# A change to a kernel

A Trainium2 kernel in raw Bass. Each change is traced through the code before it is run; then its result is given, and at the end why.

## The inputs

From the reference program:

~~~python
kernel_name = 'mk_decoder_preln_d1_seqx_r8_06d996'
~~~

The reference program's inputs, by name, type and shape:

~~~text
x: float32 [4, 256, 256]
ctx_1024: float32 [4, 256, 128]
L0_attn_Wq: float32 [256, 256]
L0_attn_Wk: float32 [256, 256]
L0_attn_Wv: float32 [256, 256]
L0_attn_Wo: float32 [256, 256]
L0_xattn_Wq: float32 [128, 128]
L0_xattn_bq: float32 [128]
L0_xattn_Wk: float32 [128, 128]
L0_xattn_bk: float32 [128]
L0_ffn_router_w: float32 [256, 64]
L0_ffn_router_bias: float32 [64]
L0_ffn_wg: float32 [64, 256, 64]
L0_ffn_wu: float32 [64, 256, 64]
L0_ffn_wd: float32 [64, 64, 256]
L0_ffn_swg: float32 [2, 256, 256]
L0_ffn_swu: float32 [2, 256, 256]
L0_ffn_swd: float32 [2, 256, 256]
~~~

## The kernel

This version passes the check below. Parts that the changes do not touch are left out, as marked.

~~~python
from contextlib import ExitStack
import concourse.bass as bass
from concourse import mybir
P = 128
ALU = mybir.AluOpType
ACT = mybir.ActivationFunctionType
F32 = mybir.dt.float32
BF16 = mybir.dt.bfloat16
I32 = mybir.dt.int32
U32 = mybir.dt.uint32
AX = mybir.AxisListType
HEADS = 16
EPS = 1e-5
MASKED = -1e30
TOP = 4
PARTS = 6
MISC_BANKS = 4
GROUP = 8
Y_SLOTS = 4
PT_SLOTS = 8
ROW_SLOTS = 4
SKIPPED = 8192
def stage_order(batches):
    order = [("ln1_stats", 0), ("ln1_apply", 0), ("x_weights",)]
    last = batches - 1
    for k in range(batches + 2):
        if k <= last:
            order += [("x_turn", k), ("qk", k, 0), ("qk", k, 1), ("v", k)]
            if k < last:
                order += [("ln1_stats", k + 1), ("ln1_apply", k + 1)]
        if 1 <= k <= last + 1:
            order += [("m_turn", k - 1), ("ctx_turn", k - 1), ("ctx_qk", k - 1)]
        if k <= last:
            order += [("stack", k, t, x, half) for t in range(2) for x in range(2) for half in range(2)]
        fill = {}
        if k >= 2:
            fill = {0: [("o_back", k - 2, 0), ("o_back", k - 2, 1)], 2: [("o_turn", k - 2)], 4: [("wo", k - 2), ("ln2_stats", k - 2)],
                    6: [("ln2_apply", k - 2), ("ln2_turn", k - 2)], 8: [("xattn", k - 2), ("ln3_stats", k - 2)],
                    10: [("ln3_apply", k - 2), ("ln3_turn", k - 2)], 12: [("router", k - 2)], 14: [("choose", k - 2)]}
        if 1 <= k <= last + 1:
            fill.setdefault(1, []).append(("energy", k - 1))
            fill.setdefault(7, []).append(("att_turn", k - 1))
        if k == last + 2:
            fill[1] = [("sh_up", 0)]
            fill[3] = [("sh_up", 1)]
            fill[5] = [("sh_up", 2)]
            fill[7] = [("sh_up", 3)]
            fill[9] = [("sh_down", 0), ("sh_down", 1)]
            fill[11] = [("sh_down", 2)]
            fill[13] = [("sh_down", 3)]
        for h in range(HEADS):
            if k <= last:
                order.append(("scores", k, h))
            if 1 <= k <= last + 1:
                order.append(("probs", k - 1, h))
                if h % 2 == 1:
                    order.append(("causal", k - 1, h // 2))
                if h % 4 == 1 and h > 4:
                    order.append(("pv", k - 1, h // 4 - 1))
            order += fill.get(h, [])
        if k <= last:
            order.append(("m_parts", k))
        if 1 <= k <= last + 1:
            order.append(("pv", k - 1, HEADS // 4 - 1))
    order += [("rank",), ("sh_up", 4), ("starts",), ("sh_up", 5), ("tiles",), ("positions",)]
    order += [("sh_up", 6), ("sh_up", 7)] + [("sh_down", T) for T in range(4, 8)]
    return order
IN_MISC = ("x_weights", "x_turn", "qk", "v", "m_turn", "ctx_turn", "ctx_qk", "stack", "energy", "att_turn",
           "o_back", "o_turn", "wo", "ln2_turn", "xattn", "ln3_turn", "router", "pv", "sh_down", "rank", "starts", "tiles")
def decoder_layer(nc, x, ctx, wq, wk, wv, wo, xwq, xbq, xwk, xbk, rw, rb, wg, wu, wd, swg, swu, swd, out):
    B, S, D = x.shape
    C = ctx.shape[2]
    E, _, F = wg.shape
    SH, _, HS = swg.shape
    DK = D // HEADS
    N = B * S
    NT = N // P
    TB = S // P
    DC = D // P
    HC = SH * HS // P
    PAIRS = N * TOP
    MAX_TILES = -(-(PAIRS // P + E) // GROUP) * GROUP
    MIN_LAST = (PAIRS // P - 1) // GROUP
    MAX_LAST = MAX_TILES // GROUP - 1
    ROW = D + 2
    SCALE = float(DK) ** -0.5
    assert TB == 2 and DC == 2 and C == P and HEADS * DK == D and F * 2 == P and D == 2 * P and HC == 4
    ORDER = stage_order(B)
    MISC = {s: i for i, s in enumerate([s for s in ORDER if s[0] in IN_MISC])}
    with ExitStack() as stack:
        def sb(name, shape, dt=F32):
            return stack.enter_context(nc.sbuf_tensor("sb_" + name, shape, dt))
        def sem(name):
            return stack.enter_context(nc.semaphore(name))
        def bank(name):
            return stack.enter_context(nc.psum_tensor("ps_" + name, [P, 512], F32))
# ... lines 97 to 99 left out
        rows_dram = nc.dram_tensor("rows_scratch", (PAIRS + P, ROW), F32, kind="Internal").ap()
        y_dram = nc.dram_tensor("y_scratch", (PAIRS, D), F32, kind="Internal").ap()
        shared_region = sb("attention_or_down", [P, E * D])
        at = [0]
        def part(words):
            at[0] += words
            return shared_region[:, at[0] - words:at[0]]
        stacks = [part(2 * HEADS * S // 2).bitcast(BF16).rearrange("p (x h t) -> p x h t", x=2, h=HEADS) for _ in range(2)]
        pt = part(PT_SLOTS * 3 * P).rearrange("p (s c) -> p s c", s=PT_SLOTS)
        stk = [part(HEADS * PARTS * DK).bitcast(BF16).rearrange("p (x h r d) -> p x h r d", x=2, h=HEADS, r=PARTS)
               for _ in range(2)]
        v_ones = [part(TB * HEADS * 32).rearrange("p (t h j) -> p t h j", t=TB, h=HEADS) for _ in range(2)]
# ... lines 112 to 120 left out
        flat = sb("flat", [P, NT, D])
# ... lines 122 to 124 left out
        row_out = rows_or_at[:, :].rearrange("p (s r) -> p s r", s=ROW_SLOTS)
# ... lines 126 to 135 left out
        ctx_qk = early[:, 1536:2048].rearrange("p (x t) -> p x t", x=2)
# ... lines 137 to 146 left out
        ident = sb("ident", [P, P])
        ident_b = sb("ident_b", [P, P], BF16)
        mask_b = sb("mask_b", [P, 2, P], BF16)
        before_b = sb("before_b", [P, P], BF16)
        ones_b = sb("ones_b", [P, P], BF16)
        ones = sb("ones", [P, P])
        before = sb("before", [E, E])
        upto = sb("upto", [E, E])
        iota_e = sb("iota_e", [P, E])
        iota_t = sb("iota_t", [P, MAX_TILES])
        iota_p = sb("iota_p", [P, 1])
        neg_half = sb("neg_half", [P, 2])
        pair_info = sb("pair_info", [P, NT * TOP, 2])
# ... lines 160 to 220 left out
        rows_filled = sem("rows_filled")
        row_sent = [sem(f"row_sent{i}") for i in range(ROW_SLOTS)]
# ... lines 223 to 228 left out
        def misc_take(eng, s):
            i = MISC[s]
            if i >= MISC_BANKS:
                eng.wait_ge(misc_free[i % MISC_BANKS], i // MISC_BANKS)
            return misc[i % MISC_BANKS]
        def misc_wait(eng, s):
            i = MISC[s]
            eng.wait_ge(misc_full[i % MISC_BANKS], i // MISC_BANKS + 1)
            return misc[i % MISC_BANKS]
        def full(s):
            return misc_full[MISC[s] % MISC_BANKS]
        def free(s):
            return misc_free[MISC[s] % MISC_BANKS]
        def as_bf16(b):
            return b[:, :].bitcast(BF16)
        def key_blocks(blocks, h):
            v = blocks.rearrange("p (a c) -> p a c", a=3)
            return (v[:, 1::-1, :], v[:, 2, :]) if h % 2 == 0 else (v[:, 1:3, :], v[:, 0, :])
        block = stack.enter_context(nc.Block())
        NG = HEADS // 4
        @block.sync
        def _(sp):
# ... lines 251 to 258 left out
            sp.dma_start(x_bias[:, 1:2], xbk.rearrange("(p o) -> p o", o=1)).then_inc(xb_in, 16)
            sp.dma_start(w_o[:, :, :], wo.rearrange("(c p) n -> p c n", p=P)).then_inc(wo_in, 16)
            sp.dma_start(r_w[:, :, :], rw.rearrange("(c p) n -> p c n", p=P)).then_inc(r_in, 16)
            sp.dma_start(r_bias[:, :], rb.rearrange("(o e) -> o e", o=1).broadcast_to([P, E])).then_inc(r_in, 16)
# ... lines 263 to 267 left out
            def load_experts(n):
                nonlocal loads
                for e0, i, w in late[loads:loads + n]:
                    sp.dma_start(gate_up[:, e0:e0 + 8, i, :], w[e0:e0 + 8].rearrange("e (p c) f -> p e (c f)", p=P)).then_inc(gu_in, 16)
                loads += n
# ... lines 273 to 283 left out
            sp.wait_ge(ln1_ok, 2 * B)
            sp.dma_start(rows_dram[PAIRS:PAIRS + P, :], flat[:, :, :].rearrange("p t d -> p (t d)")[:, 0:ROW]).then_inc(tail_in, 16)
            for e0 in range(0, E, 16):
                sp.dma_start(down_w[:, e0:e0 + 16, :], wd[e0:e0 + 16].rearrange("e f n -> f e n")).then_inc(dw_in, 16)
            for i in range(ROW_SLOTS):
                sp.wait_ge(row_sent[i], 16 * NT * TOP // ROW_SLOTS)
            sp.wait_ge(tail_in, 16)
            sp.wait_ge(tiles_ok, 1)
            sp.wait_ge(down_done, NT)
            last = nc.sync.value_load(tile_i[0:1, 2 * MAX_TILES:2 * MAX_TILES + 1], min_val=MIN_LAST, max_val=MAX_LAST)
            groups = last + 1
            def load_rows(j, i):
                first = nc.sync.value_load(tile_i[0:1, bass.ds(i + MAX_TILES, 1)], min_val=0, max_val=PAIRS)
                if not isinstance(i, int):
                    sp.wait_ge(turned, i - GROUP + 1)
                    sp.wait_ge(pair_here, i - GROUP + 1)
                sp.dma_start(row_in[:, j, :], rows_dram[bass.ds(first, P), :]).then_inc(row_here[j], 16)
# ... lines 301 to 305 left out
            for j in range(Y_SLOTS):
                sp.wait_ge(y_sent[j], groups * (16 * GROUP // Y_SLOTS))
            for T in range(NT):
                sp.dma_start(y_back[:, T, :, :], y_dram[T * P * TOP:(T + 1) * P * TOP, :].rearrange("(p k) n -> p k n", k=TOP)) \
                    .then_inc(y_loaded[T], 16)
            for T in range(NT):
                sp.wait_ge(sum_ok, T + 1)
                b, t = divmod(T, TB)
                sp.dma_start(out[b, t * P:(t + 1) * P, :], xres[:, T, :]).then_inc(stored, 16)
            sp.wait_ge(stored, 16 * NT)
        @block.tensor
        def _(pe):
            def turn(dst, src, idm, s, last):
                ins = pe.transpose(dst, src, idm)
                if last:
                    ins.then_inc(full(s), 1)
            def turn_feat(s, src):
                b = misc_take(pe, s)
                for c in range(DC):
                    for t in range(TB):
                        turn(b[:, (c * TB + t) * P:(c * TB + t + 1) * P], src[:, t, c * P:(c + 1) * P], ident[:, :], s,
                             c == DC - 1 and t == TB - 1)
            pe.wait_ge(consts, 1)
            for s in ORDER:
                stage, a = s[0], s[1:]
                if stage == "x_weights":
                    pe.wait_ge(xw_in, 32)
                    b = misc_take(pe, s)
                    for i in range(2):
                        turn(b[:, i * P:(i + 1) * P], x_w[:, i, :], ident[:, :], s, i == 1)
                elif stage == "x_turn":
                    pe.wait_ge(ln1_ok, a[0] + 1)
                    turn_feat(s, flat[:, a[0] * TB:(a[0] + 1) * TB, :])
                elif stage == "qk":
                    k, t = a
                    if k == 0 and t == 0:
# ... lines 342 to 347 left out
                elif stage == "v":
                    b = misc_take(pe, s)
                    for t in range(TB):
                        for c in range(DC):
                            ins = pe.matmul(b[:, t * D:(t + 1) * D], x_t[:, c, t * P:(t + 1) * P], w_qkv[:, c, 2 * D:3 * D],
                                            start=c == 0, stop=c == DC - 1)
                    ins.then_inc(full(s), 1)
                elif stage == "stack":
                    k, t, xx, half = a
                    pe.wait_ge(stk_ok, 2 * k + t + 1)
                    pe.wait_ge(stk3_ok, 2 * k + t + 1)
                    b = as_bf16(misc_take(pe, s))
                    for i in range(8):
                        ins = pe.transpose(b[0:PARTS * DK, i * P:(i + 1) * P],
                                           stk[t][:, xx, half * 8 + i, :, :].rearrange("p r d -> p (r d)"), ident_b[:, :])
                    ins.then_inc(full(s), 1)
                elif stage == "scores":
                    k, h = a
                    n = k * HEADS + h
# ... lines 367 to 369 left out
                    if n >= 2:
                        pe.wait_ge(scores_used, n - 1)
                    sq, b = stacks[k % 2], score_banks[n % 2]
                    R = PARTS * DK
                    pe.matmul(b[:, 0:2 * P], sq[0:R, 0, h, P:2 * P], sq[0:R, 1, h, :], start=True, stop=False, skip_group_check=True)
                    pe.matmul(b[:, 2 * P:3 * P], sq[0:R, 0, h, 0:P], sq[0:R, 1, h, 0:P], start=False, stop=False, skip_group_check=True)
                    pe.matmul(b[:, P:3 * P], ident_b[:, :], mask_b[:, :, :].rearrange("p a b -> p (a b)"),
                              start=False, stop=True, skip_group_check=True).then_inc(scores_full, 1)
                elif stage == "m_turn":
                    k, = a
                    pe.wait_ge(m_part_ok, k + 1)
                    b = as_bf16(misc_take(pe, s))
                    for t in range(TB):
                        turn(b[0:3 * HEADS, t * P:(t + 1) * P], m_part[:, t, :, :].rearrange("p r h -> p (r h)"), ident_b[:, :], s, t == 1)
                elif stage == "probs":
                    k, h = a
# ... lines 386 to 391 left out
                    R = PARTS * DK + 3
# ... lines 393 to 472 left out
                elif stage == "router":
# ... lines 474 to 478 left out
                    for t in range(TB):
                        T = k * TB + t
# ... lines 481 to 500 left out
                elif stage == "sh_down":
                    T, = a
# ... lines 503 to 518 left out
                elif stage == "starts":
# ... lines 520 to 525 left out
                    pe.matmul(b[0:E, 1:2], before[:, :], cnt[:, 0:1], start=True, stop=True)
                    pe.matmul(b[:, 64:64 + E], wide[:, 0, :], before[:, :], start=True, stop=True).then_inc(full(s), 1)
                elif stage == "tiles":
                    pe.wait_ge(span_ok, 2)
                    b = misc_take(pe, s)
                    M = MAX_TILES
                    pe.matmul(b[:, 0:M], ones[0:E, :], in_tile[:, 0, :], start=True, stop=True)
                    pe.matmul(b[:, M:2 * M], wide[:, 1, :], in_tile[:, 1, :], start=True, stop=True)
                    pe.matmul(b[:, 2 * M:3 * M], wide[:, 2, :], in_tile[:, 1, :], start=True, stop=True)
                    pe.matmul(b[:, 3 * M:3 * M + 1], ones[0:E, :], cnt[:, 1:2], start=True, stop=True).then_inc(full(s), 1)
            pe.wait_ge(tiles_ok, 1)
            for i in range(MISC_BANKS):
# ... lines 538 to 545 left out
            def read_expert(j, i):
                nc.tensor.reg_load(expert[j], tile_i[0:1, bass.ds(i, 1)])
            def expert_of(j):
                return nc.tensor.snap(expert[j], min_val=0, max_val=E - 1)
            def turn_rows(q, j, i):
                pe.wait_ge(row_here[j], q * 16 + 16)
                rows = row_in[:, j, 0:D].rearrange("p (m c) -> p c m", c=DC)
                pe.transpose(xt_b[j % 2][:, 0:P], rows[:, 0, :], ident[:, :])
                pe.transpose(xt_b[j % 2][:, P:2 * P], rows[:, 1, :], ident[:, :]).then_inc(turned, 1)
            def gate_and_up(j, i):
                e = expert_of(j)
                pe.wait_ge(xt_here, i + 1)
                b = gu_b[j % 2]
                for c in range(DC):
                    ins = pe.matmul(b[:, 0:2 * F], xt_in[:, j % 2, c, :], gate_up[:, bass.ds(e, 1), :, c * F:(c + 1) * F],
                                    start=c == 0, stop=c == DC - 1)
                ins.then_inc(gu_done, 1)
            def turn_h(j, i):
                here = i + 1 if isinstance(i, int) else nc.tensor.to_reg(i + 1)
                pe.wait_ge(tiles_ok, 1)
                pe.wait_ge(h_here, here)
                pe.transpose(ht_b[j % 2][0:F, 0:P], h_in[:, j % 2, :], ident[:, :]).then_inc(h_turned, 1)
            def down(j, i):
                e = expert_of(j)
                pe.wait_ge(ht_here, i + 1)
                if not isinstance(i, int) or i >= 2:
                    pe.wait_ge(y_here, i - 1)
                pe.matmul(y_b[j % 2][:, 0:D], ht_in[:, j % 2, :], down_w[:, bass.ds(e, 1), :], start=True, stop=True).then_inc(y_done, 1)
# ... lines 574 to 598 left out
        def _(eng):
            A = nc.scalar
            def load_context(b_):
                eng.dma_start(ctx_sb, ctx[b_].rearrange("(t p) c -> p t c", p=P)).then_inc(ctx_in, 16)
            load_context(0)
            for s in ORDER:
                stage, a = s[0], s[1:]
                if stage == "x_weights":
                    b = misc_wait(eng, s)
                    A.copy(x_wt[:, :, :], b[:, 0:2 * C].rearrange("p (x c) -> p x c", x=2)).then_inc(xwt_ok, 1)
                    eng.wait_ge(xwt_ok, 1)
                    eng.sem_inc(free(s), 1)
                elif stage == "x_turn":
                    k, = a
                    b = misc_wait(eng, s)
                    if k >= 1:
                        misc_wait(eng, ("v", k - 1))
                    A.copy(x_t, b[:, :].rearrange("p (c t) -> p c t", c=DC)).then_inc(xt_ok, 1)
                    eng.wait_ge(xt_ok, k + 1)
                    eng.sem_inc(free(s), 1)
                elif stage == "qk":
# ... lines 620 to 622 left out
                    if n >= 1:
                        eng.wait_ge(stk_ok, n)
                    A.copy(part1, b[:, :]).then_inc(part1_ok, 1)
                elif stage == "v":
                    k, = a
# ... lines 628 to 630 left out
                    if k == 0:
                        eng.wait_ge(consts, 1)
                    A.copy(v_ones[k % 2][:, :, :, 0:DK], b[:, :].rearrange("p (t h d) -> p t h d", t=TB, h=HEADS)).then_inc(v_ok, 1)
                    eng.wait_ge(v_ok, k + 1)
                    eng.sem_inc(free(s), 1)
                elif stage == "stack":
                    k, t, xx, half = a
                    if half == 1:
# ... lines 639 to 641 left out
                        A.copy(stacks[k % 2][0:PARTS * DK, xx, 8:16, t * P:(t + 1) * P],
                               b[0:PARTS * DK, :].rearrange("p (h t) -> p h t", h=8)).then_inc(stack_ok_a, 1)
                        eng.wait_ge(stack_ok_a, 4 * k + 2 * t + xx + 1)
                        eng.sem_inc(free(s), 1)
                elif stage == "m_turn":
                    k, = a
                    b = as_bf16(misc_wait(eng, s))
                    if k >= 1:
                        eng.wait_ge(m_rows, 48 * k)
                    A.copy(m_t[:, :], b[0:3 * HEADS, 0:S]).then_inc(mt_ok, 1)
                    eng.wait_ge(mt_ok, k + 1)
                    eng.sem_inc(free(s), 1)
                    for r in range(3):
                        eng.dma_start(stacks[k % 2][96 + r:97 + r, 0, :, :], m_t[HEADS * r:HEADS * (r + 1), :]).then_inc(m_rows, 16)
                elif stage == "probs":
                    k, h = a
# ... lines 658 to 662 left out
                elif stage == "pv":
# ... lines 664 to 666 left out
                    if g == 0 and k >= 1:
                        misc_wait(eng, ("o_back", k - 1, 1))
                    A.copy(o_t[:, g, :], b[:, 0:S]).then_inc(ot_ok, 1)
                    eng.wait_ge(ot_ok, NG * k + g + 1)
                    eng.sem_inc(free(s), 1)
                elif stage in ("o_turn", "ln2_turn"):
# ... lines 673 to 675 left out
                    if n >= 2:
                        misc_wait(eng, ("wo", k) if stage == "ln2_turn" else ("xattn", k - 1))
                    A.copy(feat[:, :, :], b[:, :].rearrange("p (c t) -> p c t", c=DC)).then_inc(feat_ok, 1)
                    eng.wait_ge(feat_ok, n)
                    eng.sem_inc(free(s), 1)
                elif stage == "ctx_turn":
                    k, = a
                    b = misc_wait(eng, s)
                    if k >= 1:
                        misc_wait(eng, ("ctx_qk", k - 1))
                    A.copy(ctx_t, b[:, 0:S]).then_inc(ctxt_ok, 1)
                    eng.wait_ge(ctxt_ok, k + 1)
                    eng.sem_inc(free(s), 1)
                    if k + 1 < B:
                        load_context(k + 1)
                elif stage == "ctx_qk":
                    k, = a
                    if k == 0:
                        eng.wait_ge(xb_in, 32)
                    b = misc_wait(eng, s)
                    if k >= 1:
                        misc_wait(eng, ("energy", k - 1))
                    A.activation(ctx_qk[:, 0, :], b[:, 0:S], ACT.Identity, bias=x_bias[:, 0:1])
                    A.activation(ctx_qk[:, 1, :], b[:, S:2 * S], ACT.Identity, bias=x_bias[:, 1:2]).then_inc(ctxqk_ok, 1)
                    eng.wait_ge(ctxqk_ok, k + 1)
                    eng.sem_inc(free(s), 1)
                elif stage == "energy":
                    k, = a
                    eng.wait_ge(emax_ok, k + 1)
                    b = misc_wait(eng, s)
                    if k >= 1:
                        misc_wait(eng, ("att_turn", k - 1))
                    for t in range(TB):
                        ins = A.activation(att[:, t, :], b[:, t * S:(t + 1) * S], ACT.Exp, bias=e_max[:, 2 + t:3 + t],
                                           accum_out=e_sum[:, t:t + 1])
                    ins.then_inc(esum_ok, 1)
                    eng.wait_ge(esum_ok, k + 1)
                    eng.sem_inc(free(s), 1)
                elif stage == "att_turn":
                    k, = a
                    b = misc_wait(eng, s)
                    if k >= 2:
                        misc_wait(eng, ("xattn", k - 2))
                    A.copy(att_t[:, k % 2, :, :], b[:, :].rearrange("p (c m) -> p c m", c=DC)).then_inc(attt_ok, 1)
                    eng.wait_ge(attt_ok, k + 1)
                    eng.sem_inc(free(s), 1)
                elif stage == "ln3_turn":
                    k, = a
                    b = misc_wait(eng, s)
                    A.copy(flat_t[:, :, k * S:(k + 1) * S], b[:, :].rearrange("p (c t) -> p c t", c=DC)).then_inc(flatt_ok, 1)
                    eng.wait_ge(flatt_ok, k + 1)
                    eng.sem_inc(free(s), 1)
                elif stage == "router":
                    k, = a
                    eng.wait_ge(logits_ok, k + 1)
# ... lines 731 to 733 left out
                        ins = A.activation(expd[:, t, :], logits[:, t, :], ACT.Exp, bias=r_max[:, t:t + 1], accum_out=r_sum[:, t:t + 1])
                    ins.then_inc(expd_ok, 1)
                elif stage == "sh_up":
                    i, = a
                    eng.wait_ge(up_full, i + 1)
                    if i >= 2:
                        eng.wait_ge(hid_ok, i - 1)
                    b = (score_banks, prob_banks)[i % 2][0]
                    A.activation(sil[:, i % 2, :], b[:, :], ACT.Silu).then_inc(sil_ok, 1)
            eng.wait_ge(info_ok, B)
            misc_wait(eng, ("xattn", B - 1))
            for n in range(NT * TOP):
                T, slot = n // TOP, n % ROW_SLOTS
                if n >= ROW_SLOTS:
                    eng.wait_ge(row_sent[slot], 16 * (n // ROW_SLOTS))
                A.copy(row_out[:, slot, 0:D], flat[:, T, :])
                A.copy(row_out[:, slot, D:ROW], pair_info[:, n, :]).then_inc(rows_filled, 1)
            eng.wait_ge(tiles_ok, 1)
            last = nc.scalar.value_load(tile_i[0:1, 2 * MAX_TILES:2 * MAX_TILES + 1], min_val=MIN_LAST, max_val=MAX_LAST)
            groups = last + 1
            gu_b, y_b = prob_banks, misc[2:4]
            SENT = 16 * GROUP // Y_SLOTS
            def silu(j, i):
                eng.wait_ge(gu_done, i + 1)
                if not isinstance(i, int) or i >= 2:
                    eng.wait_ge(h_here, i - 1)
                A.activation(sil_in[:, j % 2, :], gu_b[j % 2][:, 0:F], ACT.Silu).then_inc(sil_here, 1)
            def weigh(q, j, i):
                eng.wait_ge(y_done, i + 1)
                if not isinstance(i, int) or i >= Y_SLOTS:
                    eng.wait_ge(y_sent[j % Y_SLOTS], q * SENT + j // Y_SLOTS * 16)
                A.activation(y_out[:, j % Y_SLOTS, :], y_b[j % 2][:, 0:D], ACT.Copy, scale=pair_w[:, j:j + 1]).then_inc(y_here, 1)
# ... lines 766 to 782 left out
        def _(eng):
            V = nc.vector
            steps = [0]
            def then(ins):
                steps[0] += 1
                ins.then_inc(dve, 1)
                eng.wait_ge(dve, steps[0])
            def stats(k, b_):
                for t in range(TB):
                    ins = V.bn_stats(bn[:, t, :], xres[:, b_ * TB + t, :])
                then(ins)
                for t in range(TB):
                    ins = V.bn_aggr(mv[:, t, :], bn[:, t, :])
                then(ins)
                V.tensor_scalar(mv[:, :, 1], mv[:, :, 1], EPS, None, ALU.add).then_inc(var_ok, 1)
            norm = [0]
            def apply(b_, dst, done):
                norm[0] += 1
                eng.wait_ge(rstd_ok, norm[0])
                for t in range(TB):
                    ins = V.tensor_scalar(dst[:, t, :], xres[:, b_ * TB + t, :], mv[:, t, 0:1], rstd[:, t:t + 1],
                                          ALU.subtract, ALU.mult)
                ins.then_inc(done, 1)
            res = [0]
            for s in ORDER:
                stage, a = s[0], s[1:]
                if stage in ("ln1_stats", "ln2_stats", "ln3_stats"):
                    k, = a
                    if stage == "ln1_stats":
                        eng.wait_ge(x_in[k], 16)
                    stats(stage, k)
                elif stage == "ln1_apply":
                    k, = a
                    apply(k, flat[:, k * TB:(k + 1) * TB, :], ln1_ok)
                elif stage == "ln2_apply":
                    apply(a[0], tok, tok_ok)
                elif stage == "ln3_apply":
                    k, = a
                    apply(k, flat[:, k * TB:(k + 1) * TB, :], ln1_ok)
                elif stage == "qk":
                    k, t = a
                    n = 2 * k + t
                    eng.wait_ge(part1_ok, n + 1)
                    b = misc_wait(eng, s)
                    if n >= 1:
                        eng.wait_ge(stk3_ok, n)
                    V.tensor_tensor(rest, b[:, :], part1, ALU.subtract).then_inc(rest_ok, 1)
                    eng.wait_ge(rest_ok, n + 1)
                    eng.sem_inc(free(s), 1)
                    V.tensor_copy(part2, rest).then_inc(part2_ok, 1)
                    if k >= 1:
                        misc_wait(eng, ("stack", k - 1, t, 1, 1))
                    p1 = part1.rearrange("p (x h d) -> p x h d", x=2, h=HEADS)
                    p2 = part2.rearrange("p (x h d) -> p x h d", x=2, h=HEADS)
                    q_, k_ = stk[t][:, 0], stk[t][:, 1]
                    for r in range(3):
                        V.tensor_copy(q_[:, :, r, :], p1[:, 0])
                    for r in (0, 3, 5):
                        V.tensor_copy(k_[:, :, r, :], p1[:, 1])
                    eng.wait_ge(part2_ok, n + 1)
                    for r in (3, 4):
                        V.tensor_copy(q_[:, :, r, :], p2[:, 0])
                    for r in (1, 4):
                        ins = V.tensor_copy(k_[:, :, r, :], p2[:, 1])
                    ins.then_inc(stk_ok, 1)
                elif stage == "stack":
                    k, t, xx, half = a
                    if half == 0:
                        b = as_bf16(misc_wait(eng, s))
                        if k >= 2:
                            eng.wait_ge(probs_full, HEADS * (k - 1))
                        V.tensor_copy(stacks[k % 2][0:PARTS * DK, xx, 0:8, t * P:(t + 1) * P],
                                      b[0:PARTS * DK, :].rearrange("p (h t) -> p h t", h=8)).then_inc(stack_ok_d, 1)
                        eng.wait_ge(stack_ok_d, 4 * k + 2 * t + xx + 1)
                        eng.sem_inc(free(s), 1)
                elif stage == "scores":
                    k, h = a
# ... lines 860 to 863 left out
                elif stage == "m_parts":
                    k, = a
                    eng.wait_ge(scores_used, HEADS * (k + 1))
                    if k >= 1:
                        misc_wait(eng, ("m_turn", k - 1))
                    V.tensor_scalar(m_neg[:, 0, :], m_raw[:, :, 2], -1.0, None, ALU.mult)
                    then(V.tensor_tensor(m_neg[:, 1, :], m_raw[:, :, 0], m_raw[:, :, 1], ALU.max))
# ... lines 871 to 873 left out
                    then(V.tensor_copy(m_part[:, :, 1, :], m_rest[:, :, :]))
                    V.tensor_tensor(m_part[:, :, 2, :], m_rest[:, :, :], m_part[:, :, 1, :], ALU.subtract).then_inc(m_part_ok, 1)
                elif stage == "o_back":
                    k, t = a
                    b = misc_wait(eng, s)
                    heads = b[:, :].rearrange("p (h j) -> p h j", j=32)
                    if t == 0 and k >= 1:
                        misc_wait(eng, ("ln2_turn", k - 1))
                    then(V.reciprocal(o_rec[:, :], heads[:, :, DK]))
                    ins = V.tensor_tensor(tok[:, t, :].rearrange("p (h d) -> p h d", h=HEADS), heads[:, :, 0:DK],
# ... lines 884 to 923 left out
                elif stage == "choose":
# ... lines 925 to 934 left out
                    eng.wait_ge(expd_ok, k + 1)
                    misc_wait(eng, ("ln2_turn", k))
                    for t in range(TB):
                        ins = V.tensor_tensor(prod[:, t], chosen[:, T0 + t, :, :], expd[:, t, :].unsqueeze(1).to_broadcast([P, TOP, E]), ALU.mult)
# ... lines 939 to 948 left out
                elif stage == "sh_up":
# ... lines 950 to 952 left out
                    if i == HC:
                        misc_wait(eng, ("sh_down", 3))
                    b = (score_banks, prob_banks)[i % 2][1]
                    V.tensor_tensor(hid[:, j, :], b[:, :], sil[:, i % 2, :], ALU.mult).then_inc(hid_ok, 1)
                elif stage == "sh_down":
                    T, = a
# ... lines 959 to 991 left out
                elif stage == "tiles":
                    M = MAX_TILES
# ... lines 994 to 1016 left out
            def take_rows(q, j, i):
                eng.wait_ge(row_here[j], q * 16 + 16)
                if not isinstance(i, int):
                    eng.wait_ge(y_sent[j % Y_SLOTS], q * (16 * GROUP // Y_SLOTS) + 16 * (j // Y_SLOTS - 1))
                V.tensor_copy(pair_w[:, j:j + 1], row_in[:, j, D + 1:D + 2])
                V.tensor_tensor(pair_i[:, j:j + 1], row_in[:, j, D:D + 1], penalty[:, bass.ds(i, 1)], ALU.add).then_inc(pair_here, 1)
            def keep_turned(j, i):
                eng.wait_ge(turned, i + 1)
                V.tensor_copy(xt_in[:, j % 2, :, :], xt_b[j % 2][:, 0:2 * P].rearrange("p (c t) -> p c t", c=DC)).then_inc(xt_here, 1)
            def hidden(j, i):
                eng.wait_ge(sil_here, i + 1)
                V.tensor_tensor(h_in[:, j % 2, :], gu_b[j % 2][:, F:2 * F], sil_in[:, j % 2, :], ALU.mult).then_inc(h_here, 1)
            def keep_h(j, i):
                eng.wait_ge(h_turned, i + 1)
                if not isinstance(i, int) or i >= 2:
                    eng.wait_ge(y_done, i - 1)
                V.tensor_copy(ht_in[:, j % 2, :], ht_b[j % 2][0:F, 0:P]).then_inc(ht_here, 1)
# ... lines 1034 to 1050 left out
            keep_h(-1, end - 1)
            for T in range(NT):
                eng.wait_ge(y_loaded[T], 16)
                then(V.tensor_tensor(y_back[:, T, 0:2, :], y_back[:, T, 0:2, :], y_back[:, T, 2:4, :], ALU.add))
                then(V.tensor_tensor(y_back[:, T, 0, :], y_back[:, T, 0, :], y_back[:, T, 1, :], ALU.add))
                V.tensor_tensor(xres[:, T, :], xres[:, T, :], y_back[:, T, 0, :], ALU.add).then_inc(sum_ok, 1)
        @block.gpsimd
        def _(eng):
            G = nc.gpsimd
            steps = [0]
            def then(ins):
                steps[0] += 1
                ins.then_inc(pool, 1)
                eng.wait_ge(pool, steps[0])
            G.memset(ident[:, :], 0.0)
            G.memset(mask_b[:, :, :], 0.0)
            G.memset(ones[:, :], 1.0)
            G.memset(ones_b[:, :], 1.0)
            G.memset(neg_half[:, :], -0.5)
            for v in v_ones:
                then(G.memset(v[:, :, :, DK:32], 1.0))
            for st in stacks:
                then(G.memset(st[96:99, 1, :, :], 1.0))
            then(G.memset(iota_p[:, :], 0.0))
            G.affine_select(out=ident[:, :], in_=ident[:, :], pattern=[[-1, P]], compare_op=ALU.not_equal, fill=1.0, base=0, channel_multiplier=1)
            G.affine_select(out=mask_b[:, :, :], in_=mask_b[:, :, :], pattern=[[0, 2], [-1, P]], compare_op=ALU.is_ge, fill=MASKED, base=0,
                            channel_multiplier=1)
            then(G.affine_select(out=before_b[:, :], in_=ones_b[:, :], pattern=[[1, P]], compare_op=ALU.is_gt, fill=0.0, base=0,
                                 channel_multiplier=-1))
            G.affine_select(out=before[:, :], in_=ones[0:E, 0:E], pattern=[[1, E]], compare_op=ALU.is_gt, fill=0.0, base=0, channel_multiplier=-1)
            then(G.affine_select(out=upto[:, :], in_=ones[0:E, 0:E], pattern=[[1, E]], compare_op=ALU.is_ge, fill=0.0, base=0,
                                 channel_multiplier=-1))
            then(G.tensor_copy(ident_b[:, :], ident[:, :]))
            eng.sem_inc(consts, 1)
            def iotas():
                G.iota(iota_e[:, :], pattern=[[1, E]], base=0, channel_multiplier=0, allow_small_or_imprecise_dtypes=True)
                G.iota(iota_t[:, :], pattern=[[1, MAX_TILES]], base=0, channel_multiplier=0, allow_small_or_imprecise_dtypes=True)
                G.iota(iota_p[:, :], pattern=[[0, 1]], base=0, channel_multiplier=1, allow_small_or_imprecise_dtypes=True)
                then(G.iota(pair_info[:, :, 0].rearrange("p (t k) -> p t k", t=NT), pattern=[[P * TOP, NT], [1, TOP]], base=0,
                            channel_multiplier=TOP, allow_small_or_imprecise_dtypes=True))
                eng.sem_inc(iota_ok, 1)
            norm = 0
            for s in ORDER:
                stage, a = s[0], s[1:]
                if stage in ("ln1_stats", "ln2_stats", "ln3_stats"):
                    norm += 1
                    eng.wait_ge(var_ok, norm)
                    G.tensor_tensor(rstd[:, :], mv[:, :, 1], neg_half[:, :], ALU.pow).then_inc(rstd_ok, 1)
                    if norm == 1:
                        iotas()
                elif stage == "qk":
                    k, t = a
                    n = 2 * k + t
                    eng.wait_ge(part2_ok, n + 1)
                    if k >= 1:
                        misc_wait(eng, ("stack", k - 1, t, 1, 1))
                    r_ = rest.rearrange("p (x h d) -> p x h d", x=2, h=HEADS)
                    p2 = part2.rearrange("p (x h d) -> p x h d", x=2, h=HEADS)
                    G.tensor_tensor(stk[t][:, 0, :, 5, :], r_[:, 0], p2[:, 0], ALU.subtract)
                    G.tensor_tensor(stk[t][:, 1, :, 2, :], r_[:, 1], p2[:, 1], ALU.subtract).then_inc(stk3_ok, 1)
                elif stage == "causal":
                    k, i = a
                    eng.wait_ge(probs_used, k * HEADS + 2 * i + 2)
                    lo = (2 * i) % PT_SLOTS
                    v = pt[:, lo:lo + 2, :].rearrange("p s c -> p (s c)")[:, P:5 * P].rearrange("p (a c) -> p a c", a=4)
                    G.affine_select(out=v, in_=v, pattern=[[0, 4], [1, P]], compare_op=ALU.is_ge, fill=0.0, base=0,
                                    channel_multiplier=-1).then_inc(causal_ok, 1)
            eng.wait_ge(pos_ok, 1)
            for n in range(NT * TOP):
                slot = n % ROW_SLOTS
                eng.wait_ge(rows_filled, n + 1)
                G.indirect_dma_start(rows_dram, bass.IndirectOffsetOnAxis(pos_i[:, n:n + 1], 0), row_out[:, slot, :], None) \
                    .then_inc(row_sent[slot], 16)
            last = nc.gpsimd.value_load(tile_i[0:1, 2 * MAX_TILES:2 * MAX_TILES + 1], min_val=MIN_LAST, max_val=MAX_LAST)
            groups = last + 1
            bound = nc.gpsimd.to_reg(PAIRS - 1)
            def send(j, i):
                here = i + 1 if isinstance(i, int) else nc.gpsimd.to_reg(i + 1)
                eng.wait_ge(pos_ok, 1)
                eng.wait_ge(y_here, here)
                G.indirect_dma_start(y_dram, bass.IndirectOffsetOnAxis(pair_i[:, j:j + 1], 0), y_out[:, j % Y_SLOTS, :], None,
                                     bounds_check=bound, oob_is_err=False).then_inc(y_sent[j % Y_SLOTS], 16)
# ... lines 1133 to 1137 left out
_INS = ['x', 'ctx_1024', 'L0_attn_Wq', 'L0_attn_Wk', 'L0_attn_Wv', 'L0_attn_Wo', 'L0_xattn_Wq', 'L0_xattn_bq', 'L0_xattn_Wk',
        'L0_xattn_bk', 'L0_ffn_router_w', 'L0_ffn_router_bias', 'L0_ffn_wg', 'L0_ffn_wu', 'L0_ffn_wd', 'L0_ffn_swg', 'L0_ffn_swu',
        'L0_ffn_swd']
def kernel(**inputs):
# ... lines 1142 to 1146 left out
    for name in _INS:
        a = np.ascontiguousarray(inputs[name])
        arrays[f"in_{name}"] = a
        args.append(nc.dram_tensor(f"in_{name}", a.shape, mybir.dt.from_np(a.dtype), kind="ExternalInput").ap())
    args.append(nc.dram_tensor("out_0", arrays["in_x"].shape, F32, kind="ExternalOutput").ap())
# ... lines 1152 to 1155 left out
~~~

## The check

Each version is built for the chip and then run in the instruction-level simulator with its race detector on. The run must end, and the outputs must be finite and agree with the reference within bounds. A version can fail by a data race, a semaphore race, a deadlock, NaN or inf, wrong values, a read of memory that it has not written, or a refusal by the build. The simulator fills memory that was never written with NaN and refuses most reads of bytes that still belong to an earlier tile.

## Change 1, to the kernel above

~~~diff
--- before.py
+++ after.py
@@ -11,59 +11,73 @@
 AX = mybir.AxisListType
 HEADS = 16
 EPS = 1e-5
+TOP = 4
 MASKED = -1e30
-TOP = 4
 PARTS = 6
 MISC_BANKS = 4
 GROUP = 8
 Y_SLOTS = 4
 PT_SLOTS = 8
-ROW_SLOTS = 4
+ROW_SLOTS = TOP
 SKIPPED = 8192
 def stage_order(batches):
-    order = [("ln1_stats", 0), ("ln1_apply", 0), ("x_weights",)]
     last = batches - 1
-    for k in range(batches + 2):
-        if k <= last:
-            order += [("x_turn", k), ("qk", k, 0), ("qk", k, 1), ("v", k)]
-            if k < last:
-                order += [("ln1_stats", k + 1), ("ln1_apply", k + 1)]
-        if 1 <= k <= last + 1:
-            order += [("m_turn", k - 1), ("ctx_turn", k - 1), ("ctx_qk", k - 1)]
+    order = [("ln1_stats", 0), ("ln1_apply", 0), ("x_turn", 0), ("qk", 0, 0), ("qk", 0, 1), ("stack_parts", 0, 0), ("stack_parts", 0, 1),
+             ("x_weights",)]
+    for k in range(batches + 1):
+        if k >= 1:
+            order.append(("m_turn", k - 1))
         if k <= last:
             order += [("stack", k, t, x, half) for t in range(2) for x in range(2) for half in range(2)]
-        fill = {}
+            order.append(("v", k))
+        fill = {h: [] for h in range(HEADS)}
+        if k < last:
+            fill[0] += [("ln1_stats", k + 1)]
+            fill[1] += [("ln1_apply", k + 1)]
+            fill[3] += [("x_turn", k + 1)]
+            fill[5] += [("qk", k + 1, 0)]
+            fill[7] += [("stack_parts", k + 1, 0)]
+            fill[9] += [("qk", k + 1, 1)]
+            fill[11] += [("stack_parts", k + 1, 1)]
+        if 1 <= k <= last + 1:
+            fill[2] += [("ctx_turn", k - 1)]
+            fill[4] += [("ctx_qk", k - 1)]
+            fill[6] += [("energy", k - 1)]
+            fill[8] += [("energy_exp", k - 1)]
+            fill[12] += [("att_turn", k - 1)]
+        if k >= 3:
+            fill[0] += [("choose", k - 3)]
         if k >= 2:
-            fill = {0: [("o_back", k - 2, 0), ("o_back", k - 2, 1)], 2: [("o_turn", k - 2)], 4: [("wo", k - 2), ("ln2_stats", k - 2)],
-                    6: [("ln2_apply", k - 2), ("ln2_turn", k - 2)], 8: [("xattn", k - 2), ("ln3_stats", k - 2)],
-                    10: [("ln3_apply", k - 2), ("ln3_turn", k - 2)], 12: [("router", k - 2)], 14: [("choose", k - 2)]}
-        if 1 <= k <= last + 1:
-            fill.setdefault(1, []).append(("energy", k - 1))
-            fill.setdefault(7, []).append(("att_turn", k - 1))
-        if k == last + 2:
-            fill[1] = [("sh_up", 0)]
-            fill[3] = [("sh_up", 1)]
-            fill[5] = [("sh_up", 2)]
-            fill[7] = [("sh_up", 3)]
-            fill[9] = [("sh_down", 0), ("sh_down", 1)]
-            fill[11] = [("sh_down", 2)]
-            fill[13] = [("sh_down", 3)]
+            fill[0] += [("o_back", k - 2, 0)]
+            fill[1] += [("o_back", k - 2, 1)]
+            fill[3] += [("o_turn", k - 2)]
+            fill[5] += [("wo", k - 2), ("ln2_stats", k - 2)]
+            fill[7] += [("ln2_apply", k - 2), ("ln2_turn", k - 2)]
+            fill[9] += [("xattn", k - 2), ("ln3_stats", k - 2)]
+            fill[11] += [("ln3_apply", k - 2), ("ln3_turn", k - 2)]
+            fill[14] += [("router", k - 2)]
         for h in range(HEADS):
             if k <= last:
                 order.append(("scores", k, h))
-            if 1 <= k <= last + 1:
+            if k >= 1:
                 order.append(("probs", k - 1, h))
                 if h % 2 == 1:
                     order.append(("causal", k - 1, h // 2))
                 if h % 4 == 1 and h > 4:
                     order.append(("pv", k - 1, h // 4 - 1))
-            order += fill.get(h, [])
+            order += fill[h]
         if k <= last:
             order.append(("m_parts", k))
-        if 1 <= k <= last + 1:
+        if k >= 1:
             order.append(("pv", k - 1, HEADS // 4 - 1))
-    order += [("rank",), ("sh_up", 4), ("starts",), ("sh_up", 5), ("tiles",), ("positions",)]
-    order += [("sh_up", 6), ("sh_up", 7)] + [("sh_down", T) for T in range(4, 8)]
+    b = last
+    order += [("choose", b - 1), ("o_back", b, 0), ("o_back", b, 1), ("o_turn", b), ("wo", b), ("ln2_stats", b), ("ln2_apply", b), ("sh_up", 0), ("ln2_turn", b),
+              ("xattn", b), ("ln3_stats", b), ("ln3_apply", b), ("sh_up", 1), ("ln3_turn", b), ("router", b), ("sh_up", 2), ("choose", b),
+              ("rank",), ("starts",), ("tiles",), ("positions",)]
+    order += [("rows", 0), ("sh_up", 3), ("rows", 1)] + [("sh_down", T) for T in range(4)] + [("rows", 2)]
+    for j in range(4):
+        order += [("sh_up", 4 + j), ("rows", 3 + j)]
+    order += [("rows", 7)] + [("sh_down", T) for T in range(4, 8)]
     return order
 IN_MISC = ("x_weights", "x_turn", "qk", "v", "m_turn", "ctx_turn", "ctx_qk", "stack", "energy", "att_turn",
            "o_back", "o_turn", "wo", "ln2_turn", "xattn", "ln3_turn", "router", "pv", "sh_down", "rank", "starts", "tiles")
@@ -325,7 +339,7 @@
                     for t in range(TB):
                         turn(b[:, (c * TB + t) * P:(c * TB + t + 1) * P], src[:, t, c * P:(c + 1) * P], ident[:, :], s,
                              c == DC - 1 and t == TB - 1)
-            pe.wait_ge(consts, 1)
+            pe.wait_ge(ident_ok, 1)
             for s in ORDER:
                 stage, a = s[0], s[1:]
                 if stage == "x_weights":
@@ -354,6 +368,8 @@
                     ins.then_inc(full(s), 1)
                 elif stage == "stack":
                     k, t, xx, half = a
+                    if k == 0:
+                        pe.wait_ge(consts, 1)
                     pe.wait_ge(stk_ok, 2 * k + t + 1)
                     pe.wait_ge(stk3_ok, 2 * k + t + 1)
                     b = as_bf16(misc_take(pe, s))
@@ -699,10 +715,10 @@
                     A.activation(ctx_qk[:, 1, :], b[:, S:2 * S], ACT.Identity, bias=x_bias[:, 1:2]).then_inc(ctxqk_ok, 1)
                     eng.wait_ge(ctxqk_ok, k + 1)
                     eng.sem_inc(free(s), 1)
-                elif stage == "energy":
+                elif stage == "energy_exp":
                     k, = a
                     eng.wait_ge(emax_ok, k + 1)
-                    b = misc_wait(eng, s)
+                    b = misc_wait(eng, ("energy", k))
                     if k >= 1:
                         misc_wait(eng, ("att_turn", k - 1))
                     for t in range(TB):
@@ -710,7 +726,7 @@
                                            accum_out=e_sum[:, t:t + 1])
                     ins.then_inc(esum_ok, 1)
                     eng.wait_ge(esum_ok, k + 1)
-                    eng.sem_inc(free(s), 1)
+                    eng.sem_inc(free(("energy", k)), 1)
                 elif stage == "att_turn":
                     k, = a
                     b = misc_wait(eng, s)
@@ -740,14 +756,16 @@
                         eng.wait_ge(hid_ok, i - 1)
                     b = (score_banks, prob_banks)[i % 2][0]
                     A.activation(sil[:, i % 2, :], b[:, :], ACT.Silu).then_inc(sil_ok, 1)
-            eng.wait_ge(info_ok, B)
-            misc_wait(eng, ("xattn", B - 1))
-            for n in range(NT * TOP):
-                T, slot = n // TOP, n % ROW_SLOTS
-                if n >= ROW_SLOTS:
-                    eng.wait_ge(row_sent[slot], 16 * (n // ROW_SLOTS))
-                A.copy(row_out[:, slot, 0:D], flat[:, T, :])
-                A.copy(row_out[:, slot, D:ROW], pair_info[:, n, :]).then_inc(rows_filled, 1)
+                elif stage == "rows":
+                    T, = a
+                    if T == 0:
+                        eng.wait_ge(info_ok, B)
+                        misc_wait(eng, ("xattn", B - 1))
+                    for slot in range(TOP):
+                        if T >= 1:
+                            eng.wait_ge(row_sent[slot], 16 * T)
+                        A.copy(row_out[:, slot, 0:D], flat[:, T, :])
+                        A.copy(row_out[:, slot, D:ROW], pair_info[:, T * TOP + slot, :]).then_inc(rows_filled, 1)
             eng.wait_ge(tiles_ok, 1)
             last = nc.scalar.value_load(tile_i[0:1, 2 * MAX_TILES:2 * MAX_TILES + 1], min_val=MIN_LAST, max_val=MAX_LAST)
             groups = last + 1
@@ -830,20 +848,23 @@
                     eng.wait_ge(rest_ok, n + 1)
                     eng.sem_inc(free(s), 1)
                     V.tensor_copy(part2, rest).then_inc(part2_ok, 1)
+                elif stage == "stack_parts":
+                    k, t = a
+                    n = 2 * k + t
                     if k >= 1:
                         misc_wait(eng, ("stack", k - 1, t, 1, 1))
                     p1 = part1.rearrange("p (x h d) -> p x h d", x=2, h=HEADS)
                     p2 = part2.rearrange("p (x h d) -> p x h d", x=2, h=HEADS)
+                    def three(v):
+                        return v.unsqueeze(2).to_broadcast([P, HEADS, 3, DK])
+                    def two(v):
+                        return v.unsqueeze(2).to_broadcast([P, HEADS, 2, DK])
                     q_, k_ = stk[t][:, 0], stk[t][:, 1]
-                    for r in range(3):
-                        V.tensor_copy(q_[:, :, r, :], p1[:, 0])
-                    for r in (0, 3, 5):
-                        V.tensor_copy(k_[:, :, r, :], p1[:, 1])
+                    V.tensor_copy(q_[:, :, 0:3, :], three(p1[:, 0]))
+                    V.tensor_copy(k_[:, :, 2:5, :], three(p1[:, 1]))
                     eng.wait_ge(part2_ok, n + 1)
-                    for r in (3, 4):
-                        V.tensor_copy(q_[:, :, r, :], p2[:, 0])
-                    for r in (1, 4):
-                        ins = V.tensor_copy(k_[:, :, r, :], p2[:, 1])
+                    V.tensor_copy(q_[:, :, 3::2, :], two(p2[:, 0]))
+                    ins = V.tensor_copy(k_[:, :, 1::4, :], two(p2[:, 1]))
                     ins.then_inc(stk_ok, 1)
                 elif stage == "stack":
                     k, t, xx, half = a
@@ -1062,26 +1083,29 @@
                 steps[0] += 1
                 ins.then_inc(pool, 1)
                 eng.wait_ge(pool, steps[0])
-            G.memset(ident[:, :], 0.0)
-            G.memset(mask_b[:, :, :], 0.0)
-            G.memset(ones[:, :], 1.0)
-            G.memset(ones_b[:, :], 1.0)
             G.memset(neg_half[:, :], -0.5)
-            for v in v_ones:
-                then(G.memset(v[:, :, :, DK:32], 1.0))
-            for st in stacks:
-                then(G.memset(st[96:99, 1, :, :], 1.0))
-            then(G.memset(iota_p[:, :], 0.0))
-            G.affine_select(out=ident[:, :], in_=ident[:, :], pattern=[[-1, P]], compare_op=ALU.not_equal, fill=1.0, base=0, channel_multiplier=1)
-            G.affine_select(out=mask_b[:, :, :], in_=mask_b[:, :, :], pattern=[[0, 2], [-1, P]], compare_op=ALU.is_ge, fill=MASKED, base=0,
-                            channel_multiplier=1)
-            then(G.affine_select(out=before_b[:, :], in_=ones_b[:, :], pattern=[[1, P]], compare_op=ALU.is_gt, fill=0.0, base=0,
-                                 channel_multiplier=-1))
-            G.affine_select(out=before[:, :], in_=ones[0:E, 0:E], pattern=[[1, E]], compare_op=ALU.is_gt, fill=0.0, base=0, channel_multiplier=-1)
-            then(G.affine_select(out=upto[:, :], in_=ones[0:E, 0:E], pattern=[[1, E]], compare_op=ALU.is_ge, fill=0.0, base=0,
-                                 channel_multiplier=-1))
-            then(G.tensor_copy(ident_b[:, :], ident[:, :]))
-            eng.sem_inc(consts, 1)
+            then(G.memset(ident[:, :], 0.0))
+            then(G.affine_select(out=ident[:, :], in_=ident[:, :], pattern=[[-1, P]], compare_op=ALU.not_equal, fill=1.0, base=0,
+                                 channel_multiplier=1))
+            eng.sem_inc(ident_ok, 1)
+            def constants():
+                G.memset(mask_b[:, :, :], 0.0)
+                G.memset(ones[:, :], 1.0)
+                G.memset(ones_b[:, :], 1.0)
+                then(G.tensor_copy(ident_b[:, :], ident[:, :]))
+                for v in v_ones:
+                    then(G.memset(v[:, :, :, DK:32], 1.0))
+                for st in stacks:
+                    then(G.memset(st[96:99, 1, :, :], 1.0))
+                then(G.memset(iota_p[:, :], 0.0))
+                G.affine_select(out=mask_b[:, :, :], in_=mask_b[:, :, :], pattern=[[0, 2], [-1, P]], compare_op=ALU.is_ge, fill=MASKED, base=0,
+                                channel_multiplier=1)
+                then(G.affine_select(out=before_b[:, :], in_=ones_b[:, :], pattern=[[1, P]], compare_op=ALU.is_gt, fill=0.0, base=0,
+                                     channel_multiplier=-1))
+                G.affine_select(out=before[:, :], in_=ones[0:E, 0:E], pattern=[[1, E]], compare_op=ALU.is_gt, fill=0.0, base=0, channel_multiplier=-1)
+                then(G.affine_select(out=upto[:, :], in_=ones[0:E, 0:E], pattern=[[1, E]], compare_op=ALU.is_ge, fill=0.0, base=0,
+                                     channel_multiplier=-1))
+                eng.sem_inc(consts, 1)
             def iotas():
                 G.iota(iota_e[:, :], pattern=[[1, E]], base=0, channel_multiplier=0, allow_small_or_imprecise_dtypes=True)
                 G.iota(iota_t[:, :], pattern=[[1, MAX_TILES]], base=0, channel_multiplier=0, allow_small_or_imprecise_dtypes=True)
@@ -1097,6 +1121,7 @@
                     eng.wait_ge(var_ok, norm)
                     G.tensor_tensor(rstd[:, :], mv[:, :, 1], neg_half[:, :], ALU.pow).then_inc(rstd_ok, 1)
                     if norm == 1:
+                        constants()
                         iotas()
                 elif stage == "qk":
                     k, t = a
@@ -1106,8 +1131,8 @@
                         misc_wait(eng, ("stack", k - 1, t, 1, 1))
                     r_ = rest.rearrange("p (x h d) -> p x h d", x=2, h=HEADS)
                     p2 = part2.rearrange("p (x h d) -> p x h d", x=2, h=HEADS)
-                    G.tensor_tensor(stk[t][:, 0, :, 5, :], r_[:, 0], p2[:, 0], ALU.subtract)
-                    G.tensor_tensor(stk[t][:, 1, :, 2, :], r_[:, 1], p2[:, 1], ALU.subtract).then_inc(stk3_ok, 1)
+                    G.tensor_tensor(stk[t][:, 0, :, 4, :], r_[:, 0], p2[:, 0], ALU.subtract)
+                    G.tensor_tensor(stk[t][:, 1, :, 0, :], r_[:, 1], p2[:, 1], ALU.subtract).then_inc(stk3_ok, 1)
                 elif stage == "causal":
                     k, i = a
                     eng.wait_ge(probs_used, k * HEADS + 2 * i + 2)
~~~

### Trace

1. The diff in order.
 - Hunk 1: `TOP` moves above, `ROW_SLOTS = TOP` (still 4), `stage_order` is rewritten with new stages `stack_parts`, `energy_exp`, `rows`; this renumbers every `MISC` index.
 - PE: first wait is `ident_ok`; `stack` with k == 0 waits `consts`.
 - ACT: the exp of `energy` moves to `energy_exp`, still on the `energy` bank; the row loop becomes stage `rows`, touching `row_out`, `row_sent`, `rows_filled`.
 - DVE: `qk` is split, broadcast copies fill `stk[t]` in a new row order.
 - Pool: `ident` first, the rest in `constants()` after the first rstd; residual rows become 4 and 0.

2. Stage coverage with B = 4 (`sh_down` runs 0 to 7, TB = 2, so NT = 8). Here last = 3 and k runs 0 to 4. `qk`: batch 0 in the head, 1 to 3 in trips 0 to 2. `v` and `stack`: trips 0 to 3. `probs`: batches 0 to 3 in trips 1 to 4. `o_back` to `router`: batches 0, 1, 2 in trips 2, 3, 4, batch 3 in the tail. `choose`: 0 and 1 in trips 3 and 4, 2 and 3 in the tail. `sh_up`: 0, 1, 2, 3, then 4 to 7. `rows`: 0, 1, 2, 3 to 6, 7. Each appears once.

3. Do the new stack rows still form the same product? q rows: 0, 1, 2 = p1; `3::2` = rows 3, 5 = p2; row 4 = third part. k rows: `2:5` = p1; `1::4` = rows 1, 5 = p2; row 0 = third part. Pairs by row: 1·3, 1·2, 1·1, 2·1, 3·1, 2·2. The old set was 1·1, 1·2, 1·3, 2·1, 2·2, 3·1: the same six. DVE and Pool write disjoint rows, all twelve covered. The broadcast view `[P, HEADS, 3, DK]` matches `q_[:, :, 0:3, :]`.

4. Can `part1`, `part2` or `rest` be overwritten too soon? For n = 1, ACT waits `stk_ok` 1 before `A.copy(part1, ...)`; `stack_parts` (0,0) would have to come first on DVE. In the head it is listed after ("qk",0,1), while DVE's `qk` (0,1) waits `part1_ok` 2. ACT `qk` (0,1) waits `stk_ok` ≥ 1, which comes only from DVE `stack_parts` (0,0).

5. Following that: the head reads `("qk", 0, 0), ("qk", 0, 1), ("stack_parts", 0, 0), ("stack_parts", 0, 1)`. DVE executes its branches in ORDER. After `qk` (0,0) it reaches `qk` (0,1) and executes `eng.wait_ge(part1_ok, n + 1)` with n = 1, so it needs 2. `part1_ok` is incremented by `A.copy(part1, b[:, :]).then_inc(part1_ok, 1)`. ACT, for n = 1, first executes `if n >= 1: eng.wait_ge(stk_ok, n)`, needing 1. `stk_ok` is incremented only by `ins.then_inc(stk_ok, 1)`, now in `stack_parts`, behind the blocked DVE wait. Values then: `part1_ok` = 1, `stk_ok` = 0. Is n on ACT something else? Its definition is in left-out lines 620 to 622, but DVE and Pool use n = 2k + t, and the wait is meant to protect the single `part1` buffer; the old order, where `qk` raised `stk_ok` once per (k, t), fits n = 2k + t. The printed DVE wait `part1_ok` n + 1 counts one copy per (k, t) too.

6. Could another increment release either side? Pool raises only `stk3_ok` in `qk`. PE `qk` (0,1) fills its bank but raises neither. So DVE waits for ACT and ACT for DVE. Later trips differ: `qk` (k+1, 0) in `fill[5]`, `stack_parts` (k+1, 0) in `fill[7]`, `qk` (k+1, 1) in `fill[9]` alternate, as the buffers need. Only the head has both `qk` in a row.

7. If ACT did not wait, `part1` of t = 0 would be overwritten before `stack_parts` (0,0) reads it, and `V.tensor_copy(part2, rest)` of n = 1 would also replace `part2` before t = 0 is stacked. The head order is wrong either way; the wait turns it into a stop.

8. Constants. PE reads `ident` after `ident_ok`; `ident_b` and `mask_b` are first read at `stack` and `scores`, behind `consts`. ACT `v` waits `consts` at k == 0. Pool's `constants()` needs only `var_ok` 1. Closed. No hunk adds a declaration of `ident_ok`, and hunk offsets stay at 14 from `stage_order` to the PE block, so its declaration can only be in left-out lines.

9. `energy_exp`: the bank is released by `eng.sem_inc(free(("energy", k)), 1)`, once. Between `fill[6]` and `fill[8]` only `ln2_turn` takes a misc bank, so the four-bank ring has room. DVE's energy branch is left out, so where it waits for `esum_ok` cannot be read.

10. `rows`: T = 1 waits `row_sent[slot]` ≥ 16, T = 7 waits 112, equal to the old 16·(n // 4). Pool scatters after `pos_ok`, raised by DVE `positions`, ahead of all `rows` in ORDER. No cycle.

11. `choose` (k) comes before `o_back` (k+1) and `router` (k+1) on DVE, so `expd` is still the right batch; `ln1_stats`/`ln1_apply`, `ln2` and `ln3` pairs never interleave on `mv` and `rstd`.

12. Weighing. The stop in step 5 comes in batch 0, on every schedule, before any other doubtful place can matter. An undeclared `ident_ok` would stop it sooner, but that cannot be read from the printed lines. The forecast is a deadlock: DVE at `part1_ok` ≥ 2, ACT at `stk_ok` ≥ 1.

Verdict before the run: it deadlocks (chance of passing: 4 in 100).

### Result

The version deadlocked.

~~~text
DeadlockException: Deadlock detected!
simulate(): machine quiescent with 10 timeline(s) still parked — deadlock:
  Core 0: DVE waits for ACT, ACT waits for DVE.
  The program has branches, so an instruction said to be still to come may never run.
  Core 0: DVE is stuck at I-3502 (EventSemaphore, just before kernel.py:847): part1_ok (Sem131) is 1 and must be >= 2. ACT I-2620 (TensorCopy, kernel.py:641) would add 1, but ACT is stuck at it; 6 more instructions would add to it.
  Core 0: ACT is stuck at I-2620 (TensorCopy, kernel.py:641): stk_ok (Sem134) is 0 and must be >= 1. DVE I-3511 (TensorCopy, kernel.py:867) would add 1, but comes 7 instructions after I-3502, where DVE is stuck; 7 more instructions would add to it.
  Core 0: SP is stuck at I-71 (DMACopy, kernel.py:285): mt_ok (Sem141) is 0 and must be >= 1. ACT I-2658 (TensorCopy, kernel.py:667) would add 1, but comes 21 instructions after I-2620, where ACT is stuck; 3 more instructions would add to it.
  Core 0: PE is stuck at I-483 (EventSemaphore, just before kernel.py:377): stk_ok (Sem134) is 0 and must be >= 1. DVE I-3511 (TensorCopy, kernel.py:867) would add 1, but comes 7 instructions after I-3502, where DVE is stuck; 7 more i
~~~

## Trying a fix

Step 5 found it: DVE at `part1_ok` 1 needs 2, ACT at `stk_ok` 0 needs 1; PE and SP wait behind them. The message is cut. The head must put `stack_parts` (0,0) before `qk` (0,1); dropping ACT's wait would expose single `part1`.

~~~diff
--- before.py
+++ after.py
@@ -23,5 +23,5 @@
 def stage_order(batches):
     last = batches - 1
-    order = [("ln1_stats", 0), ("ln1_apply", 0), ("x_turn", 0), ("qk", 0, 0), ("qk", 0, 1), ("stack_parts", 0, 0), ("stack_parts", 0, 1),
+    order = [("ln1_stats", 0), ("ln1_apply", 0), ("x_turn", 0), ("qk", 0, 0), ("stack_parts", 0, 0), ("qk", 0, 1), ("stack_parts", 0, 1),
              ("x_weights",)]
     for k in range(batches + 1):
~~~

DVE now raises `stk_ok` to 1 before it asks for `part1_ok` 2, so ACT can copy the second part. Later trips already alternate. `stack_parts` takes no misc bank, so bank numbers stay. The risk is a fault that the stop hid: the left-out `energy` branch of DVE may wait for `esum_ok` too early, or a moved stage may race on shared memory. A pass is the likelier outcome. Chance of passing: 77 in 100.

The patched version passed the check.

The pass confirms that moving `("stack_parts", 0, 0)` before `("qk", 0, 1)` cures the cycle, and no fault that the stop hid showed in the simulator; the patched version was not run on a chip. The forecast's worry about DVE's `energy` branch, a guess at left-out lines, did not come true. The patch adds no more order than the single `part1` needs and gives up no part of the change; no other place to mend shows.

## Why change 1 failed

The deciding rule comes from the code: with one `part1` buffer, `stack_parts` for n must come between `qk` for n and `qk` for n + 1 on DVE. In the earlier passing kernel one `qk` branch did both, which kept that order. A chip would hang too: the Trainium skill's page "Debugging Trainium Hangs" names an unsatisfiable set of semaphore waits as a cause.

The trace in hindsight. The forecast of a deadlock was right, and step 5 decided it. It inferred ACT's n from left-out lines; the message bears that out, since ACT is stopped at its second copy. Step 2's B = 4 agrees with the message: one copy made, one stuck and 6 more give 8, or 2B. Step 1 has two slips that do not touch the forecast: not every `MISC` index changes, since `("x_turn", 1)`, `("qk", 1, 0)` and `("qk", 1, 1)` keep 13, 14 and 15, and Pool still sets `neg_half` before `ident`, outside `constants()`. Step 12's doubt about `ident_ok` is settled, because the simulator ran. Step 9 left DVE's energy branch open, and step 10 took the raise of `pos_ok` in `positions` from left-out lines; the failing run reached neither, but the patched version passed with both.

To carry over. When a stage is split and the increment that frees a single buffer moves to the later half, walk every place in the stage order, the prologue included. Check that, on the engine that raises the semaphore, this half comes before that engine's next wait for the refilled buffer.
